# A change to a kernel

A Trainium2 kernel in Tile for eight cores. Each change is traced through the code before it is run; then its result is given, and at the end why.

## The inputs

From the reference program:

~~~python
kernel_name = 'mk_xattn_seq_d2_seqx_r4_2575f5'
~~~

The reference program's inputs, by name, type and shape, before any split over the cores:

~~~text
x: bfloat16 [16, 256, 512]
ctx_2048: bfloat16 [16, 256, 512]
L0_xattn_theta_w: bfloat16 [128, 256]
L0_xattn_theta_b: bfloat16 [128]
L0_xattn_phi_w: bfloat16 [128, 256]
L0_xattn_phi_b: bfloat16 [128]
L0_xattn_g_w: bfloat16 [128, 256]
L0_xattn_g_b: bfloat16 [128]
L0_xattn_w_w: bfloat16 [256, 128]
L0_xattn_w_b: bfloat16 [256]
L0_xattn_bn_gamma: bfloat16 [256]
L0_xattn_bn_beta: bfloat16 [256]
L0_xattn_bn_mean: bfloat16 [256]
L0_xattn_bn_var: bfloat16 [256]
L1_xattn_Wq: bfloat16 [32, 256]
L1_xattn_bq: bfloat16 [32]
L1_xattn_Wk: bfloat16 [32, 256]
L1_xattn_bk: bfloat16 [32]
L1_xattn_Wv: bfloat16 [256, 256]
L1_xattn_bv: bfloat16 [256]
~~~

## The kernel

This version passes the check below.

~~~python
import concourse.bass as bass
import concourse.tile as tile
from concourse import mybir
from concourse import replica_groups as rg
from concourse.masks import make_identity
BF = mybir.dt.bfloat16
F32 = mybir.dt.float32
ALU = mybir.AluOpType
ACTF = mybir.ActivationFunctionType
AX = mybir.AxisListType
ET = mybir.EngineType
NB = 2
C = 256
N = 512
EPS = 1e-5
PROGRAM = """
s_ POOL -1
Tpg PE 0
wpg DVE -1
pg0_3 PE 0
pg0_0 PE 1
epg0_3 DVE -1
Tx PE 0
epg0_0 DVE -1
ws1 POOL -1
pg0_1 PE 1
wx DVE -1
cv POOL -1
epg0_1 DVE -1
pg0_2 PE 2
epg0_2 DVE -1
ws0 DVE -1
qx0 PE 0
th0m PE 3
M0 PE 2
Zm PE 1
MT0 DVE -1
Z DVE -1
Tw PE 4
th0 ACT -1
k0m PE 5
bqm PE 6
bq2 ACT -1
wsT DVE -1
k0 ACT -1
QAm0 PE -1
pg1_1 PE 1
A0m PE 4
QA0 DVE -1
q0m PE -1
pg1_0 PE 2
th1m PE 5
epg1_1 DVE -1
qp0 DVE -1
epg1_0 DVE -1
A0 ACT -1
S0_3 PE 0
Tv PE 1
S0_2 PE 4
th1 ACT -1
M1 PE 2
S0_0 PE 6
wv ACT -1
k1m PE 5
mx0_3 DVE -1
ex0_3 ACT -1
mx0_2 DVE -1
MT1 DVE -1
v0_0m PE 1
QAm1 PE -1
k1 DVE -1
v0_1m PE 0
ex0_2 ACT -1
rc0_3 DVE -1
qx1 PE 5
QA1 DVE -1
v0_0 ACT -1
dg0_3 DVE -1
T0_3 PE 2
q1m PE -1
S0_1 PE 1
rc0_2 DVE -1
dg0_2 DVE -1
mx0_0 DVE -1
qp1 DVE -1
T0_2 PE 4
wy0_1 PE 3
S1_2 PE 5
mx0_1 DVE -1
fbv POOL -1
xb0_1 POOL -1
v0_1 ACT -1
et0_3 ACT -1
et0_2 ACT -1
ex0_0 ACT -1
av0_3_0 PE -1
av0_2_0 PE -1
ex0_1 ACT -1
mx1_2 DVE -1
S1_1 PE 4
fin0_1_0 DVE -1
xb0_0 POOL -1
xb1_1 POOL -1
rc0_0 DVE -1
S1_3 PE 2
ship0_1_0 POOL -1
dg0_0 DVE -1
A1m PE 0
av0_2_1 PE -1
av0_3_1 PE -1
rc0_1 DVE -1
dg0_1 DVE -1
ex1_2 ACT -1
T0_0 PE 6
wy0_0 PE 1
fin0_1_1 DVE -1
rc1_2 DVE -1
ship0_1_1 POOL -1
et0_0 ACT -1
T0_1 PE 7
et0_1 ACT -1
v1_1m PE 5
dg1_2 POOL -1
av0_0_1 PE -1
mx1_3 DVE -1
mx1_1 DVE -1
av0_1_1 PE -1
fin0_0_1 DVE -1
ex1_3 ACT -1
rc1_3 DVE -1
av0_1_0 PE -1
A1 DVE -1
av0_0_0 PE -1
T1_2 PE 2
fin0_0_0 DVE -1
ex1_1 ACT -1
et1_2 DVE -1
v1_1 ACT -1
ship0_0_1 POOL -1
v1_0m PE 7
S1_0 PE 4
mx1_0 DVE -1
rc1_1 DVE -1
dg1_3 POOL -1
ship0_0_0 POOL -1
v1_0 ACT -1
T1_3 PE 1
et1_3 ACT -1
wy1_1 PE 5
wy1_0 PE 0
xb1_0 POOL -1
ex1_0 ACT -1
dg1_1 DVE -1
av1_2_1 PE -1
av1_3_1 PE -1
fin1_1_1 DVE -1
rc1_0 DVE -1
av1_3_0 PE -1
dg1_0 DVE -1
T1_1 PE 1
av1_2_0 PE -1
et1_1 ACT -1
ship1_1_1 POOL -1
T1_0 PE 4
av1_1_1 PE -1
fin1_1_0 DVE -1
ship1_1_0 POOL -1
et1_0 ACT -1
av1_1_0 PE -1
av1_0_0 PE -1
fin1_0_0 DVE -1
ship1_0_0 POOL -1
av1_0_1 PE -1
fin1_0_1 DVE -1
ship1_0_1 POOL -1
"""
def input_shard_spec():
    s = (("core_a", "core_b", "hbm"), None, None)
    return {"x": s, "ctx_2048": s}
def kernel(tc, ins, outs):
    nc = tc.nc
    out = outs[0]
    program = [ln.split() for ln in PROGRAM.split("\n") if ln.strip()]
    bank_of = {nm: int(bk) for nm, _, bk in program}
    eng_of = {nm: e for nm, e, _ in program}
    with (
        tc.tile_pool(name="const", bufs=1) as cp,
        tc.tile_pool(name="ps", bufs=1, space=bass.MemoryType.PSUM) as pp,
        tc.manual_schedule(engines={ET.PE, ET.DVE, ET.Activation, ET.SP, ET.Pool}),
    ):
        def bank(nm, shape, dt=F32):
            j = bank_of[nm]
            return pp.tile(shape, dt, name=f"bank{j}", tag=f"bank{j}")
        def sb(shape, dt, name):
            return cp.tile(shape, dt, name=name)
        def per_batch(shape, dt, name):
            return [cp.tile(shape, dt, name=f"{name}_{b}") for b in range(NB)]
        c2 = per_batch([128, 2, N], BF, "c2")
        xt = per_batch([128, 2, N], BF, "xt")
        xb = per_batch([128, 2, N], F32, "xb")
        phi_n = sb([128, C], BF, "phi_n")
        g_n = sb([128, C], BF, "g_n")
        th_n = sb([128, C], BF, "th_n")
        wv_n = sb([128, 2, C], BF, "wv_n")
        ww_n = sb([128, 2, 128], BF, "ww_n")
        wq_n = sb([32, C], BF, "wq_n")
        wk_n = sb([128, C], BF, "wk_n")
        pgb = sb([128, 256], BF, "pgb")
        vc = sb([128, 16], BF, "vc")
        ident = sb([128, 128], BF, "ident")
        junk = sb([128, 512], BF, "junk")
        wpg = sb([128, 2, 256], BF, "wpg")
        wvT = sb([128, 2, 256], BF, "wvT")
        wx = sb([128, 576], BF, "wx")
        wkT = wx[:, 0:256].rearrange("p (a b) -> p a b", a=2)
        wthT = wx[:, 256:512].rearrange("p (a b) -> p a b", a=2)
        wqT = wx[:, 512:576].rearrange("p (a b) -> p a b", a=2)
        wsT = sb([128, 256], BF, "wsT")
        Z = sb([128, 32], BF, "Z")
        ws_n = sb([128, 2, 128], BF, "ws_n")
        s_ = sb([128, 2], F32, "s_")
        mhalf = sb([128, 2], F32, "mhalf")
        vpe = sb([128, 2], F32, "vpe")
        cvec = sb([128, 2], F32, "cvec")
        cvb = sb([128, 2], BF, "cvb")
        fb = sb([128, 2], F32, "fb")
        bq2 = sb([128, 1], F32, "bq2")
        pgT = per_batch([128, 4, 256], BF, "pgT")
        vT = per_batch([128, 4, 256], BF, "vT")
        kr = per_batch([128, N], BF, "kr")
        th = per_batch([128, N], BF, "th")
        MT = per_batch([128, 128], BF, "MT")
        QA = per_batch([128, 32], BF, "QA")
        A = per_batch([128, 256], BF, "A")
        qp = per_batch([128, 128], BF, "qp")
        E = per_batch([128, 4, N], BF, "E")
        ETt = per_batch([128, 4, N], BF, "ET")
        o = [[sb([128, 2, 256], BF, f"o_{b}_{h}") for h in range(2)] for b in range(NB)]
        rx = [[sb([128, 7, 2, 256], BF, f"rx_{b}_{h}") for h in range(2)] for b in range(NB)]
        nmax = [[sb([128, 1], F32, f"nm_{b}_{i}") for i in range(4)] for b in range(NB)]
        ssum = [[sb([128, 1], F32, f"ss_{b}_{i}") for i in range(4)] for b in range(NB)]
        rs = [[sb([128, 1], F32, f"rs_{b}_{i}") for i in range(4)] for b in range(NB)]
        dg = [[sb([128, 128], BF, f"dg_{b}_{i}") for i in range(4)] for b in range(NB)]
        V_TH, V_BQ, V_BK, V_VAR, V_GAM, V_BET, V_MEAN, V_WB, V_BV = 0, 1, 2, 3, 5, 7, 9, 11, 13
        ctx, x = ins["ctx_2048"], ins["x"]
        CS = [slice(0, 128), slice(128, 256)]
        HS = [slice(0, 256), slice(256, 512)]
        def big(src, b):
            return src[b, :, :].rearrange("(t p) n -> p t n", p=128)
        def col(eng, where, nm):
            eng.dma_start(out=vc[:, where:where + 2], in_=ins[nm][:].rearrange("(t p) -> p t", p=128))
        nc.vector.memset(junk[:], 0.0)
        warm_act = sb([128, 8], F32, "warm_act")
        two = "(t p) c -> p t c"
        make_identity(nc, ident[:])
        nc.sync.dma_start(out=phi_n[:], in_=ins["L0_xattn_phi_w"][:, :])
        nc.scalar.dma_start(out=g_n[:], in_=ins["L0_xattn_g_w"][:, :])
        nc.sync.dma_start(out=c2[0][:], in_=big(ctx, 0))
        nc.scalar.dma_start(out=wk_n[:], in_=ins["L1_xattn_Wk"][:, :].partition_broadcast(4))
        nc.scalar.activation(out=warm_act[:], in_=junk[:, 0:8], func=ACTF.Exp)
        nc.sync.dma_start(out=th_n[:], in_=ins["L0_xattn_theta_w"][:, :])
        nc.sync.dma_start(out=xt[0][:], in_=big(x, 0))
        nc.sync.dma_start(out=wq_n[:], in_=ins["L1_xattn_Wq"][:, :])
        nc.sync.dma_start(out=ww_n[:], in_=ins["L0_xattn_w_w"][:, :].rearrange(two, p=128))
        for where, nm in ((V_WB, "L0_xattn_w_b"), (V_MEAN, "L0_xattn_bn_mean"), (V_BET, "L0_xattn_bn_beta")):
            col(nc.sync, where, nm)
        nc.sync.dma_start(out=c2[1][:], in_=big(ctx, 1))
        nc.sync.dma_start(out=wv_n[:], in_=ins["L1_xattn_Wv"][:, :].rearrange(two, p=128))
        nc.sync.dma_start(out=vc[:, V_BQ:V_BQ + 1], in_=ins["L1_xattn_bq"][:].unsqueeze(1).partition_broadcast(4))
        nc.sync.dma_start(out=xt[1][:], in_=big(x, 1))
        col(nc.sync, V_BV, "L1_xattn_bv")
        col(nc.gpsimd, V_VAR, "L0_xattn_bn_var")
        nc.gpsimd.dma_start(out=pgb[:, 0:128], in_=ins["L0_xattn_phi_b"][:].partition_broadcast(128))
        nc.gpsimd.dma_start(out=pgb[:, 128:256], in_=ins["L0_xattn_g_b"][:].partition_broadcast(128))
        col(nc.gpsimd, V_GAM, "L0_xattn_bn_gamma")
        nc.gpsimd.dma_start(out=vc[:, V_BK:V_BK + 1], in_=ins["L1_xattn_bk"][:].unsqueeze(1).partition_broadcast(4))
        nc.gpsimd.dma_start(out=vc[:, V_TH:V_TH + 1], in_=ins["L0_xattn_theta_b"][:].unsqueeze(1))
        wj = pp.tile([128, 512], F32, name="bank7", tag="bank7")
        for _ in range(5):
            nc.tensor.matmul(wj[:], lhsT=junk[:, 0:128], rhs=junk[:], start=True, stop=True)
        P = {}
        mm = nc.tensor.matmul
        def copy(nm, dst, src):
            (nc.vector.tensor_copy if eng_of[nm] == "DVE" else nc.scalar.copy)(out=dst, in_=src)
        def copy_bias(nm, dst, src, bias):
            if eng_of[nm] == "DVE":
                nc.vector.tensor_scalar(dst, src, bias, None, op0=ALU.add)
            else:
                nc.scalar.activation(out=dst, in_=src, func=ACTF.Identity, bias=bias)
        def gp(nm):
            return nc.vector if eng_of[nm] == "DVE" else nc.gpsimd
        ops = {}
        def op(fn, nm, *a):
            ops[nm] = lambda: fn(nm, *a)
        def o_Tpg(nm):
            t = P["tpg"] = bank(nm, [128, 4, 128], BF)
            for i, src in enumerate((phi_n[:, CS[0]], g_n[:, CS[0]], phi_n[:, CS[1]], g_n[:, CS[1]])):
                nc.tensor.transpose(t[:, i, :], src, ident[:])
            mm(wj[:], lhsT=junk[:, 0:128], rhs=junk[:], start=True, stop=True)
        op(o_Tpg, "Tpg")
        op(lambda nm: copy(nm, wpg[:].rearrange("p a b -> p (a b)"), P["tpg"][:].rearrange("p a b -> p (a b)")), "wpg")
        def o_Tx(nm):
            t = P["tx"] = bank(nm, [128, 576], BF)
            for cc in range(2):
                nc.tensor.transpose(t[:, cc * 128:cc * 128 + 128], wk_n[:, CS[cc]], ident[:])
            for cc in range(2):
                nc.tensor.transpose(t[:, 256 + cc * 128:384 + cc * 128], th_n[:, CS[cc]], ident[:])
            for cc in range(2):
                nc.tensor.transpose(t[:, 512 + cc * 32:544 + cc * 32], wq_n[:, CS[cc]], ident[0:32, 0:32])
        op(o_Tx, "Tx")
        op(lambda nm: copy(nm, wx[:], P["tx"][:]), "wx")
        def o_Tv(nm):
            t = P["tv"] = bank(nm, [128, 4, 128], BF)
            for i, src in enumerate((wv_n[:, 0, CS[0]], wv_n[:, 1, CS[0]], wv_n[:, 0, CS[1]], wv_n[:, 1, CS[1]])):
                nc.tensor.transpose(t[:, i, :], src, ident[:])
        op(o_Tv, "Tv")
        op(lambda nm: copy(nm, wvT[:].rearrange("p a b -> p (a b)"), P["tv"][:].rearrange("p a b -> p (a b)")), "wv")
        def o_Tw(nm):
            t = P["tw"] = bank(nm, [128, 2, 128], BF)
            for i in range(2):
                nc.tensor.transpose(t[:, i, :], ws_n[:, i, :], ident[:])
        op(o_Tw, "Tw")
        op(lambda nm: copy(nm, wsT[:], P["tw"][:].rearrange("p a b -> p (a b)")), "wsT")
        def o_s(nm):
            nc.gpsimd.memset(mhalf[:], -0.5)
            nc.gpsimd.tensor_scalar(vpe[:], vc[:, V_VAR:V_VAR + 2], EPS, None, op0=ALU.add)
            nc.gpsimd.tensor_tensor(out=s_[:], in0=vpe[:], in1=mhalf[:], op=ALU.pow)
            nc.gpsimd.tensor_tensor(out=s_[:], in0=s_[:], in1=vc[:, V_GAM:V_GAM + 2], op=ALU.mult)
        op(o_s, "s_")
        for t in range(2):
            op(lambda nm, t: gp(nm).tensor_scalar(ws_n[:, t, :], ww_n[:, t, :], s_[:, t:t + 1], None, op0=ALU.mult), f"ws{t}", t)
        def o_cv(nm):
            g = nc.gpsimd
            g.tensor_tensor(out=cvec[:], in0=vc[:, V_WB:V_WB + 2], in1=vc[:, V_MEAN:V_MEAN + 2], op=ALU.subtract)
            g.tensor_tensor(out=cvec[:], in0=cvec[:], in1=s_[:], op=ALU.mult)
            g.tensor_tensor(out=cvec[:], in0=cvec[:], in1=vc[:, V_BET:V_BET + 2], op=ALU.add)
            g.tensor_copy(out=cvb[:], in_=cvec[:])
        op(o_cv, "cv")
        op(lambda nm: nc.gpsimd.tensor_tensor(out=fb[:], in0=cvec[:], in1=vc[:, V_BV:V_BV + 2], op=ALU.add), "fbv")
        def o_Zm(nm):
            t = P["z"] = bank(nm, [128, 32])
            for i in range(2):
                mm(t[:], lhsT=ws_n[:, i, :], rhs=wqT[:, i, :], start=i == 0, stop=i == 1)
        op(o_Zm, "Zm")
        op(lambda nm: copy(nm, Z[:], P["z"][:]), "Z")
        def o_bqm(nm):
            t = P["bq"] = bank(nm, [128, 1])
            for r in range(4):
                for i in range(2):
                    mm(t[32 * r:32 * r + 32, :], lhsT=wqT[:, i, :], rhs=cvb[:, i:i + 1], start=i == 0, stop=i == 1,
                       tile_position=(0, 32 * r))
        op(o_bqm, "bqm")
        op(lambda nm: copy_bias(nm, bq2[:], P["bq"][:], vc[:, V_BQ:V_BQ + 1]), "bq2")
        def pg_mm(ps, b, m):
            for cc in range(2):
                mm(ps, lhsT=c2[b][:, cc, m * 128:(m + 1) * 128], rhs=wpg[:, cc, :], start=cc == 0, stop=cc == 1)
        def o_pg0(nm, m):
            P[nm] = bank(nm, [128, 256])
            pg_mm(P[nm][:], 0, m)
        def o_pg1(nm, mp):
            P[nm] = bank(nm, [128, 2, 256])
            for mi in range(2):
                pg_mm(P[nm][:, mi, :], 1, mp * 2 + mi)
        for m in range(4):
            op(o_pg0, f"pg0_{m}", m)
            op(lambda nm, m: nc.vector.tensor_tensor(out=pgT[0][:, m, :], in0=P[nm[1:]][:], in1=pgb[:], op=ALU.add), f"epg0_{m}", m)
        for mp in range(2):
            op(o_pg1, f"pg1_{mp}", mp)
            op(lambda nm, mp: nc.vector.tensor_tensor(out=pgT[1][:, mp * 2:mp * 2 + 2, :], in0=P[nm[1:]][:],
                                                      in1=pgb[:].unsqueeze(1).to_broadcast([128, 2, 256]), op=ALU.add), f"epg1_{mp}", mp)
        def o_proj(nm, wT, src):
            P[nm] = bank(nm, [128, N])
            for cc in range(2):
                mm(P[nm][:], lhsT=wT[:, cc, :], rhs=src[:, cc, :], start=cc == 0, stop=cc == 1)
        def o_vm(nm, b, mp):
            P[nm] = bank(nm, [128, 2, 256])
            for mi in range(2):
                m = mp * 2 + mi
                for cc in range(2):
                    mm(P[nm][:, mi, :], lhsT=c2[b][:, cc, m * 128:(m + 1) * 128], rhs=wvT[:, cc, :], start=cc == 0, stop=cc == 1)
        def o_M(nm, b):
            P[nm] = bank(nm, [128, 160])
            for m in range(4):
                mm(P[nm][:, 0:128], lhsT=pgT[b][:, m, 128:256], rhs=pgT[b][:, m, 0:128], start=m == 0, stop=m == 3)
        def o_MT(nm, b):
            src = P[f"M{b}"][:, 0:128]
            if eng_of[nm] == "DVE":
                nc.vector.tensor_scalar(MT[b][:], src, 1.0 / N, None, op0=ALU.mult)
            else:
                nc.scalar.mul(MT[b][:], src, 1.0 / N)
        def o_Am(nm, b):
            P[nm] = bank(nm, [128, 256])
            mm(P[nm][:], lhsT=MT[b][:], rhs=wsT[:], start=True, stop=True)
        def o_qx(nm, b):
            ps = P[f"q{b}"] = bank(nm, [128, 128])
            for i in range(4):
                for cc in range(2):
                    mm(ps[32 * i:32 * i + 32, :], lhsT=wqT[:, cc, :], rhs=xt[b][:, cc, i * 128:(i + 1) * 128],
                       start=cc == 0, stop=False, tile_position=(0, 32 * i))
        def o_qm(nm, b):
            ps = P[f"q{b}"]
            for i in range(4):
                mm(ps[32 * i:32 * i + 32, :], lhsT=QA[b][:], rhs=th[b][:, i * 128:(i + 1) * 128],
                   start=False, stop=True, tile_position=(0, 32 * i))
        def o_S(nm, b, i):
            P[nm] = bank(nm, [128, N])
            r = slice(32 * i, 32 * i + 32)
            mm(P[nm][:], lhsT=qp[b][r, :], rhs=kr[b][r, :], start=True, stop=True, tile_position=(32 * i, 0))
        def o_mx(nm, b, i):
            nc.vector.tensor_reduce(out=nmax[b][i][:], in_=P[f"S{b}_{i}"][:], axis=AX.X, op=ALU.max, negate=True)
        def o_ex(nm, b, i):
            nc.scalar.activation(out=E[b][:, i, :], in_=P[f"S{b}_{i}"][:], func=ACTF.Exp, bias=nmax[b][i][:], accum_out=ssum[b][i][:])
        def o_T(nm, b, i):
            P[nm] = bank(nm, [128, 4, 128])
            for j in range(4):
                mm(P[nm][:, j, :], lhsT=E[b][:, i, j * 128:(j + 1) * 128], rhs=dg[b][i][:], start=True, stop=True)
        def o_xb(nm, b, h):
            for cc in range(2):
                nc.gpsimd.tensor_scalar(xb[b][:, cc, HS[h]], xt[b][:, cc, HS[h]], fb[:, cc:cc + 1], None, op0=ALU.add)
        def o_wy(nm, b, h):
            ps = P[f"O{b}_{h}"] = bank(nm, [128, 2, 256])
            for cc in range(2):
                mm(ps[:, cc, :], lhsT=A[b][:, CS[cc]], rhs=th[b][:, HS[h]], start=cc == 0, stop=False, skip_group_check=True)
        def o_av(nm, b, i, ccs):
            h, ii = divmod(i, 2)
            for cc in ccs:
                for j in range(4):
                    mm(P[f"O{b}_{h}"][:, cc, ii * 128:(ii + 1) * 128], lhsT=vT[b][:, j, CS[cc]],
                       rhs=ETt[b][:, j, i * 128:(i + 1) * 128], start=False, stop=j == 3, skip_group_check=True)
        def o_fin(nm, b, h, c):
            nc.vector.tensor_tensor(out=o[b][h][:, c, :], in0=P[f"O{b}_{h}"][:, c, :], in1=xb[b][:, c, HS[h]], op=ALU.add)
        outv = out[:, :, :].rearrange("(r b) (t p) n -> p b r t n", b=NB, p=128)
        ships = [nm for nm, _, _ in program if nm.startswith("ship")]
        def o_ship(nm, b, h, c):
            pi = ships.index(nm)
            o_, rx_ = o[b][h], rx[b][h]
            cs = range(c.start, c.stop)
            for arm in tc.SwitchCoreId(engines=[ET.Pool, ET.SP], n=128):
                rank = arm.logical % 8
                base = arm.logical - rank
                if rank == 0:
                    if pi == 0:
                        cl.wait_entry_barrier(synchronizes=[r[:] for rr in rx for r in rr])
                    nc.sync.dma_start(out=outv[:, b, 0, c, HS[h]], in_=o_[:, c, :])
                    for grp, (lo, hi) in enumerate(((1, 4), (4, 8))):
                        inc = sum(rg.get_cc_xor_peer_info(base + r, r).peer_dma_mask.bit_count() for r in range(lo, hi))
                        cl.wait_inc(cl.sems[pi * 2 + grp], inc, acquire=[rx_[:, lo - 1:hi - 1, c, :]])
                        for t in cs:
                            nc.sync.dma_start(out=outv[:, b, lo:hi, t, HS[h]], in_=rx_[:, lo - 1:hi - 1, t, :])
                else:
                    info = rg.get_cc_xor_peer_info(arm.logical, rank)
                    cl.remote_dma(rx_[:, rank - 1, c, :], o_[:, c, :], remote_sem=cl.sems[pi * 2 + (0 if rank < 4 else 1)],
                                  pid=info.peer_pid, routing_id=info.peer_routing_id, dma_engine_mask=info.peer_dma_mask)
        BOTH = slice(0, 2)
        for b in range(NB):
            op(o_proj, f"k{b}m", wkT, c2[b])
            op(lambda nm, b: copy_bias(nm, kr[b][:], P[nm + "m"][:], vc[:, V_BK:V_BK + 1]), f"k{b}", b)
            op(o_proj, f"th{b}m", wthT, xt[b])
            op(lambda nm, b: copy_bias(nm, th[b][:], P[nm + "m"][:], vc[:, V_TH:V_TH + 1]), f"th{b}", b)
            for m in range(2):
                op(o_vm, f"v{b}_{m}m", b, m)
                op(lambda nm, b, m: copy(nm, vT[b][:, m * 2:m * 2 + 2, :], P[nm + "m"][:]), f"v{b}_{m}", b, m)
            op(o_M, f"M{b}", b)
            op(o_MT, f"MT{b}", b)
            op(lambda nm, b: mm(P[f"M{b}"][:, 128:160], lhsT=MT[b][:], rhs=Z[:], start=True, stop=True), f"QAm{b}", b)
            op(lambda nm, b: copy(nm, QA[b][:], P[f"M{b}"][:, 128:160]), f"QA{b}", b)
            op(o_Am, f"A{b}m", b)
            op(lambda nm, b: copy(nm, A[b][:], P[f"A{b}m"][:]), f"A{b}", b)
            op(o_qx, f"qx{b}", b)
            op(o_qm, f"q{b}m", b)
            op(lambda nm, b: copy_bias(nm, qp[b][:], P[f"q{b}"][:], bq2[:]), f"qp{b}", b)
            for i in range(4):
                op(o_S, f"S{b}_{i}", b, i)
                op(o_mx, f"mx{b}_{i}", b, i)
                op(o_ex, f"ex{b}_{i}", b, i)
                op(lambda nm, b, i: nc.vector.reciprocal(out=rs[b][i][:], in_=ssum[b][i][:]), f"rc{b}_{i}", b, i)
                op(lambda nm, b, i: gp(nm).tensor_scalar(dg[b][i][:], ident[:], rs[b][i][:], None, op0=ALU.mult), f"dg{b}_{i}", b, i)
                op(o_T, f"T{b}_{i}", b, i)
                op(lambda nm, b, i: copy(nm, ETt[b][:, :, i * 128:(i + 1) * 128], P[f"T{b}_{i}"][:]), f"et{b}_{i}", b, i)
                op(o_av, f"av{b}_{i}", b, i, (0, 1))
                for cc in range(2):
                    op(o_av, f"av{b}_{i}_{cc}", b, i, (cc,))
            for h in range(2):
                op(o_xb, f"xb{b}_{h}", b, h)
                op(o_wy, f"wy{b}_{h}", b, h)
                op(o_fin, f"fin{b}_{h}", b, h, BOTH)
                op(o_ship, f"ship{b}_{h}", b, h, BOTH)
                for cc in range(2):
                    op(o_fin, f"fin{b}_{h}_{cc}", b, h, slice(cc, cc + 1))
                    op(o_ship, f"ship{b}_{h}_{cc}", b, h, slice(cc, cc + 1))
        with tc.collective(replica_groups=[list(range(8))], shared_outs=[r[:] for rr in rx for r in rr], sems=2 * len(ships)) as cl:
            for nm, _, _ in program:
                ops[nm]()
~~~

## The check

Each version is built for the chip and then run in the instruction-level simulator with its race detector on. The run must end, and the outputs must be finite and agree with the reference within bounds. A version can fail by a data race, a semaphore race, a deadlock, NaN or inf, wrong values, a read of memory that it has not written, or a refusal by the build. The simulator fills memory that was never written with NaN and refuses most reads of bytes that still belong to an earlier tile. Tile gives a tile its slot at its first write; tiles of one tag take their slots in the order in which the code first writes them, while other ready work may be reordered; a deadlock over slots is found when the kernel is built.

## Change 1, to the kernel above

~~~diff
--- before.py
+++ after.py
@@ -14,165 +14,150 @@
 N = 512
 EPS = 1e-5
 PROGRAM = """
-s_ POOL -1
 Tpg PE 0
 wpg DVE -1
 pg0_3 PE 0
-pg0_0 PE 1
 epg0_3 DVE -1
-Tx PE 0
-epg0_0 DVE -1
+pg0_1 PE 1
+s_ POOL -1
 ws1 POOL -1
-pg0_1 PE 1
-wx DVE -1
 cv POOL -1
 epg0_1 DVE -1
-pg0_2 PE 2
+Tx PE 2
+wx DVE -1
+pg0_2 PE 0
 epg0_2 DVE -1
+pg0_0 PE 1
+epg0_0 DVE -1
+th0m PE 2
+qx0 PE 0
+M0 PE 1
 ws0 DVE -1
-qx0 PE 0
-th0m PE 3
-M0 PE 2
-Zm PE 1
+th0 ACT -1
+Zm PE 3
+k0m PE 4
+Tw PE 2
+Z ACT -1
+fbv POOL -1
+xb0_0 POOL -1
+k0 ACT -1
 MT0 DVE -1
-Z DVE -1
-Tw PE 4
-th0 ACT -1
-k0m PE 5
-bqm PE 6
+QAm0 PE -1
+pg1_1 PE 3
+bqm PE 5
+wsT ACT -1
 bq2 ACT -1
-wsT DVE -1
-k0 ACT -1
-QAm0 PE -1
-pg1_1 PE 1
-A0m PE 4
 QA0 DVE -1
 q0m PE -1
-pg1_0 PE 2
-th1m PE 5
+qp0 ACT -1
+pg1_0 PE 1
+th1m PE 2
 epg1_1 DVE -1
-qp0 DVE -1
+S0 PE 0,3,5,4
+A0m PE 6
+th1 ACT -1
+A0 ACT -1
 epg1_0 DVE -1
-A0 ACT -1
-S0_3 PE 0
 Tv PE 1
-S0_2 PE 4
-th1 ACT -1
-M1 PE 2
-S0_0 PE 6
+M1 PE 7
+mx0_0 DVE -1
 wv ACT -1
-k1m PE 5
+k1m PE 2
+ex0_0 ACT -1
+mx0_1 DVE -1
+MT1 DVE -1
+ex0_1 ACT -1
 mx0_3 DVE -1
 ex0_3 ACT -1
+v0_1m PE 1
+QAm1 PE -1
+v0_0m PE 6
+rc0_0 DVE -1
+QA1 DVE -1
+q1m PE 7
+dg0_0 DVE -1
+rc0_1 DVE -1
+v0_1 DVE -1
+rc0_3 DVE -1
+T0_0 PE 3
+xb1_1 POOL -1
+k1 ACT -1
+dg0_1 POOL -1
+qp1 DVE -1
+T0_1 PE 1
 mx0_2 DVE -1
-MT1 DVE -1
-v0_0m PE 1
-QAm1 PE -1
-k1 DVE -1
-v0_1m PE 0
+et0_0 DVE -1
+S1 PE 2,7,4,0
+v0_0 ACT -1
+mx1_3 DVE -1
+et0_1 ACT -1
+dg0_3 POOL -1
 ex0_2 ACT -1
-rc0_3 DVE -1
-qx1 PE 5
-QA1 DVE -1
-v0_0 ACT -1
-dg0_3 DVE -1
-T0_3 PE 2
-q1m PE -1
-S0_1 PE 1
+T0_3 PE 6
+et0_3 ACT -1
 rc0_2 DVE -1
+xb0_1 POOL -1
 dg0_2 DVE -1
-mx0_0 DVE -1
-qp1 DVE -1
-T0_2 PE 4
-wy0_1 PE 3
-S1_2 PE 5
-mx0_1 DVE -1
-fbv POOL -1
-xb0_1 POOL -1
-v0_1 ACT -1
-et0_3 ACT -1
+wy0_0 PE 1
+av0_0_0 PE -1
+av0_1_0 PE -1
+fin0_0_0 DVE -1
+ship0_0_0 POOL -1
+av0_1_1 PE -1
+av0_0_1 PE -1
+mx1_2 DVE -1
+ex1_3 ACT -1
+T0_2 PE 6
+wy0_1 PE 5
+fin0_0_1 DVE -1
+ship0_0_1 POOL -1
+av0_3 PE -1
 et0_2 ACT -1
-ex0_0 ACT -1
-av0_3_0 PE -1
-av0_2_0 PE -1
-ex0_1 ACT -1
-mx1_2 DVE -1
-S1_1 PE 4
-fin0_1_0 DVE -1
-xb0_0 POOL -1
-xb1_1 POOL -1
-rc0_0 DVE -1
-S1_3 PE 2
-ship0_1_0 POOL -1
-dg0_0 DVE -1
-A1m PE 0
-av0_2_1 PE -1
-av0_3_1 PE -1
-rc0_1 DVE -1
-dg0_1 DVE -1
+mx1_0 DVE -1
 ex1_2 ACT -1
-T0_0 PE 6
-wy0_0 PE 1
-fin0_1_1 DVE -1
+ex1_0 ACT -1
+av0_2 PE -1
+A1m PE 6
+v1_0m PE 1
+rc1_3 DVE -1
+A1 ACT -1
+v1_1m PE 4
+fin0_1 DVE -1
+dg1_3 POOL -1
+T1_3 PE 6
 rc1_2 DVE -1
-ship0_1_1 POOL -1
-et0_0 ACT -1
-T0_1 PE 7
-et0_1 ACT -1
-v1_1m PE 5
-dg1_2 POOL -1
-av0_0_1 PE -1
-mx1_3 DVE -1
+ship0_1 POOL -1
+v1_0 ACT -1
+wy1_0 PE 5
+rc1_0 DVE -1
+dg1_0 POOL -1
+v1_1 ACT -1
+dg1_2 DVE -1
+T1_2 PE 1
 mx1_1 DVE -1
-av0_1_1 PE -1
-fin0_0_1 DVE -1
-ex1_3 ACT -1
-rc1_3 DVE -1
-av0_1_0 PE -1
-A1 DVE -1
-av0_0_0 PE -1
-T1_2 PE 2
-fin0_0_0 DVE -1
+et1_3 DVE -1
+et1_2 DVE -1
 ex1_1 ACT -1
-et1_2 DVE -1
-v1_1 ACT -1
-ship0_0_1 POOL -1
-v1_0m PE 7
-S1_0 PE 4
-mx1_0 DVE -1
+xb1_0 POOL -1
+T1_0 PE 2
 rc1_1 DVE -1
-dg1_3 POOL -1
-ship0_0_0 POOL -1
-v1_0 ACT -1
-T1_3 PE 1
-et1_3 ACT -1
-wy1_1 PE 5
-wy1_0 PE 0
-xb1_0 POOL -1
-ex1_0 ACT -1
 dg1_1 DVE -1
+wy1_1 PE 4
+av1_3_1 PE -1
+av1_3_0 PE -1
+av1_2_0 PE -1
+fin1_1_0 DVE -1
+T1_1 PE 1
+et1_0 ACT -1
 av1_2_1 PE -1
-av1_3_1 PE -1
 fin1_1_1 DVE -1
-rc1_0 DVE -1
-av1_3_0 PE -1
-dg1_0 DVE -1
-T1_1 PE 1
-av1_2_0 PE -1
+ship1_1_0 POOL -1
+av1_0 PE -1
+ship1_1_1 POOL -1
 et1_1 ACT -1
-ship1_1_1 POOL -1
-T1_0 PE 4
-av1_1_1 PE -1
-fin1_1_0 DVE -1
-ship1_1_0 POOL -1
-et1_0 ACT -1
-av1_1_0 PE -1
-av1_0_0 PE -1
-fin1_0_0 DVE -1
-ship1_0_0 POOL -1
-av1_0_1 PE -1
-fin1_0_1 DVE -1
-ship1_0_1 POOL -1
+av1_1 PE -1
+fin1_0 DVE -1
+ship1_0 POOL -1
 """
 def input_shard_spec():
     s = (("core_a", "core_b", "hbm"), None, None)
@@ -181,15 +166,15 @@
     nc = tc.nc
     out = outs[0]
     program = [ln.split() for ln in PROGRAM.split("\n") if ln.strip()]
-    bank_of = {nm: int(bk) for nm, _, bk in program}
+    bank_of = {nm: [int(v) for v in bk.split(",")] for nm, _, bk in program}
     eng_of = {nm: e for nm, e, _ in program}
     with (
         tc.tile_pool(name="const", bufs=1) as cp,
         tc.tile_pool(name="ps", bufs=1, space=bass.MemoryType.PSUM) as pp,
         tc.manual_schedule(engines={ET.PE, ET.DVE, ET.Activation, ET.SP, ET.Pool}),
     ):
-        def bank(nm, shape, dt=F32):
-            j = bank_of[nm]
+        def bank(nm, shape, dt=F32, which=0):
+            j = bank_of[nm][which]
             return pp.tile(shape, dt, name=f"bank{j}", tag=f"bank{j}")
         def sb(shape, dt, name):
             return cp.tile(shape, dt, name=name)
@@ -204,17 +189,17 @@
         wv_n = sb([128, 2, C], BF, "wv_n")
         ww_n = sb([128, 2, 128], BF, "ww_n")
         wq_n = sb([32, C], BF, "wq_n")
-        wk_n = sb([128, C], BF, "wk_n")
+        wk_n = sb([32, C], BF, "wk_n")
         pgb = sb([128, 256], BF, "pgb")
         vc = sb([128, 16], BF, "vc")
         ident = sb([128, 128], BF, "ident")
         junk = sb([128, 512], BF, "junk")
         wpg = sb([128, 2, 256], BF, "wpg")
         wvT = sb([128, 2, 256], BF, "wvT")
-        wx = sb([128, 576], BF, "wx")
-        wkT = wx[:, 0:256].rearrange("p (a b) -> p a b", a=2)
-        wthT = wx[:, 256:512].rearrange("p (a b) -> p a b", a=2)
-        wqT = wx[:, 512:576].rearrange("p (a b) -> p a b", a=2)
+        wx = sb([128, 384], BF, "wx")
+        wkT = wx[:, 0:64].rearrange("p (a b) -> p a b", a=2)
+        wqT = wx[:, 64:128].rearrange("p (a b) -> p a b", a=2)
+        wthT = wx[:, 128:384].rearrange("p (a b) -> p a b", a=2)
         wsT = sb([128, 256], BF, "wsT")
         Z = sb([128, 32], BF, "Z")
         ws_n = sb([128, 2, 128], BF, "ws_n")
@@ -256,7 +241,7 @@
         nc.sync.dma_start(out=phi_n[:], in_=ins["L0_xattn_phi_w"][:, :])
         nc.scalar.dma_start(out=g_n[:], in_=ins["L0_xattn_g_w"][:, :])
         nc.sync.dma_start(out=c2[0][:], in_=big(ctx, 0))
-        nc.scalar.dma_start(out=wk_n[:], in_=ins["L1_xattn_Wk"][:, :].partition_broadcast(4))
+        nc.scalar.dma_start(out=wk_n[:], in_=ins["L1_xattn_Wk"][:, :])
         nc.scalar.activation(out=warm_act[:], in_=junk[:, 0:8], func=ACTF.Exp)
         nc.sync.dma_start(out=th_n[:], in_=ins["L0_xattn_theta_w"][:, :])
         nc.sync.dma_start(out=xt[0][:], in_=big(x, 0))
@@ -289,6 +274,8 @@
                 nc.scalar.activation(out=dst, in_=src, func=ACTF.Identity, bias=bias)
         def gp(nm):
             return nc.vector if eng_of[nm] == "DVE" else nc.gpsimd
+        def rep4(ap):
+            return ap.unsqueeze(1).to_broadcast([128, 4, 32])
         ops = {}
         def op(fn, nm, *a):
             ops[nm] = lambda: fn(nm, *a)
@@ -300,13 +287,13 @@
         op(o_Tpg, "Tpg")
         op(lambda nm: copy(nm, wpg[:].rearrange("p a b -> p (a b)"), P["tpg"][:].rearrange("p a b -> p (a b)")), "wpg")
         def o_Tx(nm):
-            t = P["tx"] = bank(nm, [128, 576], BF)
-            for cc in range(2):
-                nc.tensor.transpose(t[:, cc * 128:cc * 128 + 128], wk_n[:, CS[cc]], ident[:])
-            for cc in range(2):
-                nc.tensor.transpose(t[:, 256 + cc * 128:384 + cc * 128], th_n[:, CS[cc]], ident[:])
-            for cc in range(2):
-                nc.tensor.transpose(t[:, 512 + cc * 32:544 + cc * 32], wq_n[:, CS[cc]], ident[0:32, 0:32])
+            t = P["tx"] = bank(nm, [128, 384], BF)
+            for cc in range(2):
+                nc.tensor.transpose(t[:, cc * 32:cc * 32 + 32], wk_n[:, CS[cc]], ident[0:32, 0:32])
+            for cc in range(2):
+                nc.tensor.transpose(t[:, 128 + cc * 128:256 + cc * 128], th_n[:, CS[cc]], ident[:])
+            for cc in range(2):
+                nc.tensor.transpose(t[:, 64 + cc * 32:96 + cc * 32], wq_n[:, CS[cc]], ident[0:32, 0:32])
         op(o_Tx, "Tx")
         op(lambda nm: copy(nm, wx[:], P["tx"][:]), "wx")
         def o_Tv(nm):
@@ -345,10 +332,8 @@
         op(lambda nm: copy(nm, Z[:], P["z"][:]), "Z")
         def o_bqm(nm):
             t = P["bq"] = bank(nm, [128, 1])
-            for r in range(4):
-                for i in range(2):
-                    mm(t[32 * r:32 * r + 32, :], lhsT=wqT[:, i, :], rhs=cvb[:, i:i + 1], start=i == 0, stop=i == 1,
-                       tile_position=(0, 32 * r))
+            for i in range(2):
+                mm(t[:], lhsT=rep4(wqT[:, i, :]), rhs=cvb[:, i:i + 1], start=i == 0, stop=i == 1)
         op(o_bqm, "bqm")
         op(lambda nm: copy_bias(nm, bq2[:], P["bq"][:], vc[:, V_BQ:V_BQ + 1]), "bq2")
         def pg_mm(ps, b, m):
@@ -371,7 +356,7 @@
         def o_proj(nm, wT, src):
             P[nm] = bank(nm, [128, N])
             for cc in range(2):
-                mm(P[nm][:], lhsT=wT[:, cc, :], rhs=src[:, cc, :], start=cc == 0, stop=cc == 1)
+                mm(P[nm][:], lhsT=wT(cc), rhs=src[:, cc, :], start=cc == 0, stop=cc == 1)
         def o_vm(nm, b, mp):
             P[nm] = bank(nm, [128, 2, 256])
             for mi in range(2):
@@ -398,14 +383,17 @@
                     mm(ps[32 * i:32 * i + 32, :], lhsT=wqT[:, cc, :], rhs=xt[b][:, cc, i * 128:(i + 1) * 128],
                        start=cc == 0, stop=False, tile_position=(0, 32 * i))
         def o_qm(nm, b):
+            if f"qx{b}" not in bank_of:
+                o_qx(nm, b)
             ps = P[f"q{b}"]
             for i in range(4):
                 mm(ps[32 * i:32 * i + 32, :], lhsT=QA[b][:], rhs=th[b][:, i * 128:(i + 1) * 128],
                    start=False, stop=True, tile_position=(0, 32 * i))
-        def o_S(nm, b, i):
-            P[nm] = bank(nm, [128, N])
-            r = slice(32 * i, 32 * i + 32)
-            mm(P[nm][:], lhsT=qp[b][r, :], rhs=kr[b][r, :], start=True, stop=True, tile_position=(32 * i, 0))
+        def o_S(nm, b):
+            for i in range(4):
+                ps = P[f"S{b}_{i}"] = bank(nm, [128, N], which=i)
+                r = slice(32 * i, 32 * i + 32)
+                mm(ps[:], lhsT=qp[b][r, :], rhs=kr[b][r, :], start=True, stop=True, tile_position=(32 * i, 0))
         def o_mx(nm, b, i):
             nc.vector.tensor_reduce(out=nmax[b][i][:], in_=P[f"S{b}_{i}"][:], axis=AX.X, op=ALU.max, negate=True)
         def o_ex(nm, b, i):
@@ -453,9 +441,9 @@
                                   pid=info.peer_pid, routing_id=info.peer_routing_id, dma_engine_mask=info.peer_dma_mask)
         BOTH = slice(0, 2)
         for b in range(NB):
-            op(o_proj, f"k{b}m", wkT, c2[b])
+            op(o_proj, f"k{b}m", lambda cc: rep4(wkT[:, cc, :]), c2[b])
             op(lambda nm, b: copy_bias(nm, kr[b][:], P[nm + "m"][:], vc[:, V_BK:V_BK + 1]), f"k{b}", b)
-            op(o_proj, f"th{b}m", wthT, xt[b])
+            op(o_proj, f"th{b}m", lambda cc: wthT[:, cc, :], xt[b])
             op(lambda nm, b: copy_bias(nm, th[b][:], P[nm + "m"][:], vc[:, V_TH:V_TH + 1]), f"th{b}", b)
             for m in range(2):
                 op(o_vm, f"v{b}_{m}m", b, m)
@@ -469,8 +457,8 @@
             op(o_qx, f"qx{b}", b)
             op(o_qm, f"q{b}m", b)
             op(lambda nm, b: copy_bias(nm, qp[b][:], P[f"q{b}"][:], bq2[:]), f"qp{b}", b)
+            op(o_S, f"S{b}", b)
             for i in range(4):
-                op(o_S, f"S{b}_{i}", b, i)
                 op(o_mx, f"mx{b}_{i}", b, i)
                 op(o_ex, f"ex{b}_{i}", b, i)
                 op(lambda nm, b, i: nc.vector.reciprocal(out=rs[b][i][:], in_=ssum[b][i][:]), f"rc{b}_{i}", b, i)
~~~

### Trace

1. Diff, in order.
   - `PROGRAM`: new order, banks and engines. S becomes one op per batch with four banks. `qx1` is dropped. Ships fall from eight to six.
   - `bank_of` becomes a list, and `bank` gains `which`.
   - `wk_n` shrinks from [128,256] to [32,256], and its DMA loses `partition_broadcast(4)`.
   - `wx` shrinks from 576 to 384 columns: wkT 0:64, wqT 64:128, wthT 128:384.
   - `rep4` makes a step-0 view [128,4,32].
   - `o_Tx` has new columns. `o_bqm` is two matmuls to all 128 partitions. `o_proj` takes a callable.
   - `o_qm` may call `o_qx`. `o_S` loops over i.

2. Names. Every line runs `ops[nm]()`. `S0` and `S1` come from `op(o_S, f"S{b}", b)`. `av0_3`, `av0_2`, `av1_0`, `av1_1`, `fin0_1`, `fin1_0`, `ship0_1` and `ship1_0` already had registrations with `(0, 1)` or `BOTH`. `int(v) for v in bk.split(",")` turns "0,3,5,4" into four numbers and "-1" into [-1]. The callables `lambda cc: ...` capture no loop variable. Names resolve.

3. Is `wx` fully written before the copy? wk transposes fill 0:32 and 32:64. th fills 128:256 and 256:384. wq fills `64 + cc * 32:96 + cc * 32`, which is 64:96 and 96:128. That covers 0:384. The PSUM tile is 768 bytes, inside one bank. The [32,128] input with `ident[0:32, 0:32]` gives [128,32], the shape wq uses. Runs are even and 4-byte aligned, so the paired 2-byte transpose writes land at their own addresses, as the Trainium skill's page on PSUM requires.

4. Does `rep4` keep the values? `wkT[:, cc, :]` is [128,32]; unsqueezed and broadcast it is [[row,128],[0,4],[1,32]], 128 weight columns. Column 32r+j is weight j, so `kr` partition 32r+j holds row j of k, as when `wk_n` held four copies. `bqm` gives the same replication in [128,1], matching `bq2` and the fourfold `V_BQ`. Is it legal? Dim 0 steps one row and later dims are element steps, which is how the Trainium skill's SBUF page describes an operand; a zero step on a read stays inside the row. Whether the builder accepts a three-dimensional lhsT is not shown by a printed line; nothing printed forbids it. This remains the least certain point.

5. Banks, first third. 0: Tpg, `wpg` reads, pg0_3, `epg0_3`, pg0_2, `epg0_2`, qx0. 1: pg0_1, `epg0_1`, pg0_0, `epg0_0`, M0. 2: Tx, `wx`, th0m, `th0`, Tw. 3: Zm, `Z`, pg1_1. 4: k0m. 5: bqm. M0 needs all four `pgT[0]` slices; epg0_3, 0_1, 0_2 and 0_0 stand before it. Zm needs ws1 and ws0, both before it. Each bank's last reader precedes its next writer.

6. Query accumulation. qx0 starts bank 0 with `start=cc == 0, stop=False`, and q0m adds with `start=False`. Between them PE touches banks 1, 2, 3, 4 and 5 only, so no start clears bank 0. The four outputs lie in different quadrants. For batch 1, "qx1" is not in `bank_of`, so `o_qx(nm, b)` runs with nm "q1m", bank 7, and sets `P["q1"]`. Bank 7's M1 was last read by `QA1`, one line earlier. QA[1] and th[1] are already written.

7. S0 on 0,3,5,4: earlier readers are `qp0` (0), `epg1_1` (3), `bq2` (5) and `k0` (4), all before S0. S1 on 2,7,4,0: `k1` (2), `qp1` (7), `ex0_3` (4), `ex0_0` (0), all before S1. Could the four row tiles collide? They use tile rows 0, 32, 64 and 96 and four distinct banks in each batch, so two row tiles of one batch never meet in one bank.

8. Middle of the order. Bank 1: pg1_0, `epg1_0`, Tv, `wv`, v0_1m, `v0_1`, T0_1, `et0_1`, wy0_0, `fin0_0_1`, v1_0m, `v1_0`, T1_2, `et1_2`, T1_1. Bank 6: A0m, `A0`, v0_0m, `v0_0`, T0_3, `et0_3`, T0_2, `et0_2`, A1m, `A1`, T1_3. Bank 3: S0_1, `ex0_1`, T0_0. Bank 5: S0_2, `ex0_2`, wy0_1, `fin0_1`, wy1_0. Bank 4: S1_2, `ex1_2`, v1_1m, `v1_1`, wy1_1. Bank 2: S1_0, `ex1_0`, T1_0. No old tile is read after its successor is written, so no slot cycle arises.

9. Output groups. wy0_0 starts with cc 0; cc 1 finds clear bits and overwrites. av0_0_0 and av0_1_0 complete plane 0 before `fin0_0_0`; av0_1_1 and av0_0_1 complete plane 1 before `fin0_0_1`. Bank 1 gets no other start between. The PE writes beside the DVE read share a bank within one tile, where Tile serialises the pair. For O1_1, av1_3_0 and av1_2_0 precede `fin1_1_0`, and av1_2_1 follows av1_3_1 before `fin1_1_1`. av0_3 and av0_2 precede `fin0_1`; av1_0 and av1_1 precede `fin1_0`.

10. Softmax producers. Each mx precedes its ex, each ex its rc, each rc its dg, each dg its T. Latest cases: `mx0_2`, `ex0_2`, `rc0_2`, `dg0_2`, T0_2; and `mx1_1`, `ex1_1`, `rc1_1`, `dg1_1`, T1_1. Each et precedes its av: `et0_2` before av0_2, `et1_0` before av1_0, `et1_1` before av1_1. v0_0 and v0_1 precede av0_0_0; v1_0 and v1_1 precede av1_3_1. xb0_0, xb0_1, xb1_1 and xb1_0 stand after `fbv` and before their fins.

11. Engine moves. Pool newly receives only dg work on SBUF; `gp` never hands it PSUM. ACT takes Z, wsT, qp0, k1 and A1, PSUM reads to SBUF, which are legal. `copy_bias` for qp0 uses Identity with a [128,1] bias.

12. Ships. Six ships give pi 0 to 5 and `sems=2 * len(ships)` = 12; the largest index is 5*2+1 = 11. Ships cover (0,0) cc 0 and 1, (0,1) both, (1,1) cc 0 and 1, (1,0) both: all of out. For `BOTH`, each rank but 0 still issues one remote DMA per ship, and the increment is summed from one mask per sending rank, so the count does not depend on the width of c. The rx slice [.,2,256] matches o's shape, and `for t in cs` stores both planes. The entry barrier sits in pi 0, still the first ship emitted. Peers wait for nothing from rank 0 after it, so a rank-0 wait cannot close a cycle. The internals of `cl` are not printed.

13. Weighing. No stale read, bank overlap, lost partial sum or changed semaphore count was found. The riskiest new access is the step-0 stationary operand `rep4(wkT[:, cc, :])`; its 128 columns match the 128 output partitions of `bank(nm, [128, N])`. A build refusal there is the main remaining possibility. The forecast is a pass.

Verdict before the run: it passes the check (chance of passing: 85 in 100).

### Result

The version was refused by the build.

~~~text
AssertionError: matmul: the stationary operand (lhsT) lowers to [[384, 128], [0, 4], [1, 32]], which must be a [K, M] pattern with exactly one free dimension (got 3 dims including the partition dim); slice or rearrange lhsT so its free dims merge (the compiler back end: "RHS AP can only have one free dimension")
~~~

## Trying a fix

The message says that a stationary operand must have one free dimension but lowers to [[384, 128], [0, 4], [1, 32]]. The step of 384 is the row of `wx`; [0, 4] and [1, 32] come from `rep4`, and a step of 0 cannot merge with a step of 1. The change's lines `lhsT=rep4(wqT[:, i, :])` in `o_bqm` and `lambda cc: rep4(wkT[:, cc, :])` for both batches pass such views, so both places carry the fault. A repair can supply 128 contiguous weight columns while keeping the single loads and 32-column transposes. The `wx` copy can use `rep4` on its source, which is no stationary operand, and write four copies into SBUF. The 32-column `wqT` for `o_Zm` and `o_qx` then becomes the first copy of each chunk.

~~~diff
--- before.py
+++ after.py
@@ -197,8 +197,9 @@
         wpg = sb([128, 2, 256], BF, "wpg")
         wvT = sb([128, 2, 256], BF, "wvT")
-        wx = sb([128, 384], BF, "wx")
-        wkT = wx[:, 0:64].rearrange("p (a b) -> p a b", a=2)
-        wqT = wx[:, 64:128].rearrange("p (a b) -> p a b", a=2)
-        wthT = wx[:, 128:384].rearrange("p (a b) -> p a b", a=2)
+        wx = sb([128, 768], BF, "wx")
+        wkT = wx[:, 0:256].rearrange("p (a b) -> p a b", a=2)
+        wq4 = wx[:, 256:512].rearrange("p (a b) -> p a b", a=2)
+        wqT = wq4[:, :, 0:32]
+        wthT = wx[:, 512:768].rearrange("p (a b) -> p a b", a=2)
         wsT = sb([128, 256], BF, "wsT")
         Z = sb([128, 32], BF, "Z")
@@ -296,5 +297,10 @@
                 nc.tensor.transpose(t[:, 64 + cc * 32:96 + cc * 32], wq_n[:, CS[cc]], ident[0:32, 0:32])
         op(o_Tx, "Tx")
-        op(lambda nm: copy(nm, wx[:], P["tx"][:]), "wx")
+        def o_wx(nm):
+            t = P["tx"]
+            for g in range(4):
+                copy(nm, wx[:, g * 128:(g + 1) * 128].rearrange("p (a b) -> p a b", a=4), rep4(t[:, g * 32:(g + 1) * 32]))
+            copy(nm, wx[:, 512:768], t[:, 128:384])
+        op(o_wx, "wx")
         def o_Tv(nm):
             t = P["tv"] = bank(nm, [128, 4, 128], BF)
@@ -334,5 +340,5 @@
             t = P["bq"] = bank(nm, [128, 1])
             for i in range(2):
-                mm(t[:], lhsT=rep4(wqT[:, i, :]), rhs=cvb[:, i:i + 1], start=i == 0, stop=i == 1)
+                mm(t[:], lhsT=wq4[:, i, :], rhs=cvb[:, i:i + 1], start=i == 0, stop=i == 1)
         op(o_bqm, "bqm")
         op(lambda nm: copy_bias(nm, bq2[:], P["bq"][:], vc[:, V_BQ:V_BQ + 1]), "bq2")
@@ -442,5 +448,5 @@
         BOTH = slice(0, 2)
         for b in range(NB):
-            op(o_proj, f"k{b}m", lambda cc: rep4(wkT[:, cc, :]), c2[b])
+            op(o_proj, f"k{b}m", lambda cc: wkT[:, cc, :], c2[b])
             op(lambda nm, b: copy_bias(nm, kr[b][:], P[nm + "m"][:], vc[:, V_BK:V_BK + 1]), f"k{b}", b)
             op(o_proj, f"th{b}m", lambda cc: wthT[:, cc, :], xt[b])
~~~

Every stationary slice of `wx` now has one free dimension of step 1. The four broadcast copies fill columns 0:512 and the last fills 512:768, so no column stays unwritten. The tile grows by 768 bytes per partition, a small amount. The new risk is the broadcast read from PSUM, a form printed so far only for an SBUF operand. A fault in the new order or the wider ships, hidden by the early refusal, is the other risk. A pass is the likelier outcome. Chance of passing: 86 in 100.

The patched version passed the check.

The pass confirms that plain 128-column operands, filled by broadcast copies out of PSUM, build and give right values, and that the new order and wider ships pass; the patched version was not run on a chip. It cures the fault for the check. It gives up the single `wx` copy for five and the narrow tile for 768 columns. The replication could instead be done by more transposes in `o_Tx`.

## Why change 1 failed

The rule that decides the case is the message's: a stationary operand has one free dimension after lowering. These two free dimensions would merge only if the outer step equalled the inner step times the inner count, here 1 × 32. Before the change `wk_n` was loaded four times over, so its transposes left real columns, and `o_bqm` used 32-column operands, two for each `tile_position`.

On a chip. The build refuses this version, so no program exists and nothing reaches a chip.

The trace in hindsight. Step 4 went wrong. It wrote down the very pattern, `[[row,128],[0,4],[1,32]]`, and asked whether it was legal. It then let the question rest on the rule that later dims are element steps and on "nothing printed forbids it". That SBUF rule says where an operand's partitions come from; it grants no number of free dimensions to a matmul's stationary operand.

The printed code gave a warning. Every lhsT before the change was one partition dimension and one free run, such as `wT[:, cc, :]` or `MT[b][:]`, so `rep4` made a kind of operand with no precedent there. Testing whether [0, 4] and [1, 32] merge takes one line.

Step 13 named this operand as the riskiest access and a build refusal as the main remaining possibility, but supported it with "its 128 columns match", which counts columns and not dimensions. Step 4's column order, 32r+j, holds, and the patched version keeps it with real copies.

To carry over. When a change feeds a broadcast view to a matmul as lhsT, check whether its free dimensions merge into one: a step-0 dimension over a run of 32 does not, and the builder refuses it. Replicating the data in the copy that fills the tile leaves a mergeable operand.
